# A change to a kernel

A Trainium2 kernel in raw Bass for eight cores. Each change is traced through the code before it is run; then its result is given, and at the end why.

## The inputs

From the reference program:

~~~python
kernel_name = 'mk_conv_seq_d1_conv_nchw512_6cd7ee'
_drawn_inputs = setup_inputs
def setup_inputs(seed: int = 0):
    np.random.seed(seed)
    _w = jnp.asarray
    def _rec_inputs():
        import jax
        import jax.numpy as jnp
        _gk = jax.random.key(seed)
        x = -9.26e-05 + 0.9999 * jax.random.normal(jax.random.fold_in(_gk, 1), (8, 512, 96, 96), jnp.float32)
        return x
    x = _rec_inputs()
    def _L0_conv_setup():
        import jax, jax.numpy as jnp
        import numpy as np
        C = 512
        CQK = C // 8
        key = jax.random.key(seed)
        ks = jax.random.split(key, 8)
        x = jax.random.normal(ks[0], (8, C, 96, 96), dtype=jnp.float32)
        wq = jax.random.normal(ks[1], (CQK, C), dtype=jnp.float32) * 0.02
        bq = jnp.zeros((CQK,), dtype=jnp.float32)
        wk = jax.random.normal(ks[2], (CQK, C), dtype=jnp.float32) * 0.02
        bk = jnp.zeros((CQK,), dtype=jnp.float32)
        wv = jax.random.normal(ks[3], (C, C), dtype=jnp.float32) * 0.02
        bv = jnp.zeros((C,), dtype=jnp.float32)
        gamma = jnp.ones((1,), dtype=jnp.float32) * 0.5
        return {'x': x, 'wq': wq, 'bq': bq, 'wk': wk, 'bk': bk, 'wv': wv, 'bv': bv, 'gamma': gamma}
    _L0_conv_all = _L0_conv_setup()
    _L0_conv_in = {k: v for k, v in _L0_conv_all.items() if k in ('wq', 'bq', 'wk', 'bk', 'wv', 'bv', 'gamma', )}
    del _L0_conv_all
    return {
        "x": x,
        "L0_conv_wq": _L0_conv_in["wq"],
        "L0_conv_bq": _L0_conv_in["bq"],
        "L0_conv_wk": _L0_conv_in["wk"],
        "L0_conv_bk": _L0_conv_in["bk"],
        "L0_conv_wv": _L0_conv_in["wv"],
        "L0_conv_bv": _L0_conv_in["bv"],
        "L0_conv_gamma": _L0_conv_in["gamma"],
    }
def setup_inputs(seed=0):
    import zlib
    import numpy as np
    out = dict(_drawn_inputs(seed))
    spreads = {'L0_conv_bq': (0.0, 0.299), 'L0_conv_bk': (0.0, 0.8), 'L0_conv_bv': (0.0, 0.1)}
    factors = {}
    for name, (base, spread) in spreads.items():
        noise = np.random.default_rng([zlib.crc32(name.encode()), seed]).standard_normal(out[name].shape)
        drawn = base * np.exp(spread * noise) if base else spread * noise
        out[name] = jnp.asarray(drawn.astype(out[name].dtype))
    for name, factor in factors.items():
        out[name] = (out[name] * factor).astype(out[name].dtype)
    return out
~~~

## The kernel

This version passes the check below.

~~~python
from contextlib import ExitStack
import concourse.bass as bass
from concourse import mybir
ALU = mybir.AluOpType
ACT = mybir.ActivationFunctionType
AX_X = mybir.AxisListType.X
F32 = mybir.dt.float32
F32R = mybir.dt.float32r
P = 128
def build(nc, x_cols, x_pix, x_grp, wqk_t, bqk, wv_t, bv, gamma, out):
    C, W, H = x_cols.shape
    CQK = wqk_t.shape[1] // 2
    KT = C // P
    L = H
    PIX = H * W
    LINES = 4
    UP = LINES * L
    COLS = W // LINES
    ROWS = H // LINES
    UNITS = COLS + ROWS
    TURNED = 5
    AHEAD = 5
    EARLY = 3
    FIRST = 2
    BLOCK = 32
    TERMS = 3
    assert H == W and 2 * CQK == P and C % P == 0 and W % LINES == 0 and UP <= 512 and LINES == KT == 4
    x_blocks = x_grp.rearrange("(k p) g w j -> p k (g w j)", p=P)
    x_col_blocks = x_cols.rearrange("(k p) w h -> p k (w h)", p=P)
    out_blocks = out.rearrange("(k p) g w j -> p k (g w j)", p=P)
    wv_tiles = wv_t.rearrange("(k p) c -> p k c", p=P)
    with ExitStack() as ctx:
        def sb(name, shape, dt=F32, stack=ctx):
            return stack.enter_context(nc.sbuf_tensor(name, shape, dt))
        def ps(name):
            return ctx.enter_context(nc.psum_tensor(name, [P, 512], F32))
        def sem(name):
            return ctx.enter_context(nc.semaphore(name))
        with ExitStack() as columns_only:
            wqk_hi = sb("wqk_hi", [P, KT, P], F32R, columns_only)
            wqk_lo = sb("wqk_lo", [P, KT, P], F32R, columns_only)
            x_hi = sb("x_hi", [P, KT, UP], F32R, columns_only)
            x_lo = sb("x_lo", [P, KT, UP], F32R, columns_only)
            arrivals = sb("arrivals", [P, KT * C], F32, columns_only)
            qk_line = sb("qk_line", [P, UP], F32, columns_only)
            probs_turned_odd = sb("probs_turned_odd", [L, LINES, L], F32, columns_only)
            probs_odd = sb("probs_odd", [L, LINES, L], F32, columns_only)
        wv_hi = sb("wv_hi", [P, KT, C], F32R)
        wv_lo = sb("wv_lo", [P, KT, C], F32R)
        y_hi = sb("y_hi", [P, KT, UP], F32R)
        y_lo = sb("y_lo", [P, KT, UP], F32R)
        sb("beyond_columns", [P, KT * C + 3 * UP - 2 * KT * UP])
        x_in = arrivals[:, 0:KT * UP].rearrange("p (k n) -> p k n", k=KT)
        wqk_raw = arrivals[:, KT * UP:KT * (UP + P)].rearrange("p (k c) -> p k c", k=KT)
        wv_raw = arrivals[:, :].rearrange("p (k c) -> p k c", k=KT)
        y = sb("y", [P, KT, PIX])
        qk = sb("qk", [P, PIX])
        x_early = [None] + [y[:, :, t * UP:(t + 1) * UP] for t in range(1, EARLY + 1)]
        k_line = sb("k_line", [P, UP])
        x_turned = sb("x_turned", [L, TURNED, C])
        probs_even = sb("probs_even", [L, LINES, L])
        probs_turned_even = sb("probs_turned_even", [L, LINES, L])
        small = sb("small", [P, 2 + 2 * KT + 3 * LINES])
        bqk_col = small[:, 0:1]
        gamma_col = small[:, 1:2]
        bv_col = small[:, 2:2 + KT]
        bias_col = small[:, 2 + KT:2 + 2 * KT]
        neg_max, row_sum, row_inv = [
            small[0:L, 2 + 2 * KT + LINES * n:2 + 2 * KT + LINES * (n + 1)] for n in range(3)]
        v_ps = [ps("v_ps%d" % m) for m in range(KT)]
        y_ps = [ps("y_ps0"), ps("y_ps1"), ps("y_ps2")]
        score_banks = [ps("score_bank"), v_ps[1]]
        qk_ps = [bank[:, 0:UP] for bank in (v_ps[0], y_ps[2])]
        score_ps = [bank[0:L, 0:UP].rearrange("h (j g) -> h j g", j=LINES) for bank in score_banks]
        place = [u % 2 if u <= COLS + 1 else 0 for u in range(UNITS)]
        scores_of = [score_ps[n] for n in place]
        probs_of = [[probs_even, probs_odd][n] for n in place]
        turned_of = [[probs_turned_even, probs_turned_odd][n] for n in place]
        def unit_before(u):
            return next((n for n in range(u - 1, -1, -1) if place[n] == place[u]), None)
        y_bank = [[y_ps[0], y_ps[1], v_ps[2], v_ps[3]][line % 4] if line < W else y_ps[line % 3]
                  for line in range(W + H)]
        def line_before(line):
            return next((n for n in range(line - 1, -1, -1) if y_bank[n] is y_bank[line]), None)
        def y_tile(line):
            return y_bank[line][:, 0:KT * L].rearrange("p (k g) -> p k g", k=KT)
        def y_by_group(line):
            return y_bank[line][:, 0:KT * L].rearrange("p (k g j) -> p k g j", k=KT, j=LINES)
        wqk_in, small_in = sem("wqk_in"), sem("small_in")
        wv_in = [sem("wv_in%d" % k) for k in range(KT)]
        x_arrived = [sem("x_arrived%d" % k) for k in range(KT)]
        x_early_in = [None] + [[sem("x_early_in%d_%d" % (t, k)) for k in range(KT)] for t in range(1, EARLY + 1)]
        turned_in = [sem("turned_in%d" % n) for n in range(TURNED)]
        rest_in = [sem("rest_in0"), sem("rest_in1")]
        out_stored = sem("out_stored")
        proj_done, scores_done, mix_done = sem("proj_done"), sem("scores_done"), sem("mix_done")
        y_used, v_done = sem("y_used"), sem("v_done")
        wv_hi_done = sem("wv_hi_done")
        x_hi_done, qk_out, exp_done, row_staged, y_hi_done = (
            sem("x_hi_done"), sem("qk_out"), sem("exp_done"), sem("row_staged"), sem("y_hi_done"))
        wqk_hi_done, wqk_lo_done = sem("wqk_hi_done"), sem("wqk_lo_done")
        first_x_lo_done, bias_done = sem("first_x_lo_done"), sem("bias_done")
        pad_zeroed = sem("pad_zeroed")
        max_done, inv_done, probs_done, turn_done = (
            sem("max_done"), sem("inv_done"), sem("probs_done"), sem("turn_done"))
        column_staged, out_done = sem("column_staged"), sem("out_done")
        odd_y_out, y_out = sem("odd_y_out"), sem("y_out")
        def y_taken(line):
            if line < W:
                return (odd_y_out if line % 2 else y_out), line // 2 + 1
            return y_out, W // 2 + line - W + 1
        wv_scaled, wv_lo_done = sem("wv_scaled"), sem("wv_lo_done")
        x_lo_done, y_lo_done = sem("x_lo_done"), sem("y_lo_done")
        def x_split(t, k):
            if t < FIRST:
                return first_x_lo_done, t * KT + k + 1
            return x_lo_done, (t - FIRST) * KT + k + 1
        def x_of(t):
            return x_early[t] if 1 <= t <= EARLY else x_in
        def row_pixels(row, n):
            return slice(row * W, (row + n) * W)
        def group(g):
            return row_pixels(g * LINES, LINES)
        def y_column(line):
            return y[:, :, :].rearrange("p k (g w j) -> p k g w j", w=W, j=LINES)[:, :, :, line, :]
        def y_row(row):
            return y[:, :, group(row // LINES)].rearrange("p k (w j) -> p k w j", j=LINES)[:, :, :, row % LINES]
        def by_columns(t, unit):
            return t.rearrange("p (h w) -> p w h", w=W)[:, unit * LINES:(unit + 1) * LINES, :]
        block = ctx.enter_context(nc.Block())
        @block.sync
        def _(sp):
            def load_x(t, k):
                if t >= 1:
                    before = t - 1 if t > EARLY + 1 else 0
                    sp.wait_ge(*x_split(before, k))
                sp.dma_start(x_in[:, k, :], x_col_blocks[:, k, t * UP:(t + 1) * UP]).then_inc(x_arrived[k], 16)
            def load_early_x(t, k):
                sp.dma_start(x_early[t][:, k, :], x_col_blocks[:, k, t * UP:(t + 1) * UP])\
                  .then_inc(x_early_in[t][k], 16)
            def load_turned(line):
                if line >= TURNED:
                    sp.wait_ge(mix_done, line - TURNED + 1)
                pixels = x_pix[:, line, :] if line < W else x_pix[line - W, :, :]
                sp.dma_start(x_turned[:, line % TURNED, :], pixels).then_inc(turned_in[line % TURNED], 16)
            def load_wv(k):
                sp.wait_ge(*x_split(COLS - 1, KT - 1))
                sp.dma_start(wv_raw[:, k, :], wv_tiles[:, k, :]).then_inc(wv_in[k], 16)
            def load_rest(g):
                sp.wait_ge(y_lo_done, (g + 1) * KT)
                sp.dma_start(y[:, :, group(g)], x_blocks[:, :, group(g)]).then_inc(rest_in[g % 2], 16)
            sp.dma_start(wqk_raw, wqk_t.rearrange("(k p) c -> p k c", p=P)).then_inc(wqk_in, 16)
            for k in range(KT):
                load_x(0, k)
            for k in range(KT - 1):
                load_early_x(1, k)
            sp.dma_start(bqk_col, bqk).then_inc(small_in, 16)
            sp.dma_start(bv_col, bv).then_inc(small_in, 16)
            sp.dma_start(gamma_col, gamma.to_broadcast([P, 1])).then_inc(small_in, 16)
            load_early_x(1, KT - 1)
            for k in range(KT):
                load_early_x(2, k)
            for n in range(LINES):
                load_early_x(3, n)
                load_turned(n)
            load_turned(LINES)
            for k in range(KT):
                load_x(EARLY + 1, k)
            for t in range(COLS):
                for j in range(LINES):
                    load_turned(t * LINES + j + TURNED)
                    if t == 0 and j == LINES - 1:
                        for k in range(KT):
                            load_x(AHEAD, k)
                    elif 1 <= t < COLS - AHEAD:
                        load_x(t + AHEAD, j)
                    if t + AHEAD == COLS + 1:
                        load_wv(j)
            for g in range(-2, ROWS):
                for j in range(LINES):
                    if g >= 0 and j == LINES - 1:
                        for m in range(KT):
                            if m % 2 == 1 or g == ROWS - 1:
                                ms = slice(m, m + 1) if g == ROWS - 1 else slice(m - 1, m + 1)
                                sp.wait_ge(out_done, g * KT + m + 1)
                                sp.dma_start(out_blocks[:, ms, group(g)],
                                             y[:, ms, group(g)]).then_inc(out_stored, 16)
                    line = (COLS + g + 2) * LINES + j + TURNED
                    if line < UNITS * LINES:
                        load_turned(line)
                    if g == 0 and j == 0:
                        load_rest(0)
                if 0 <= g < ROWS - 1:
                    load_rest(g + 1)
            sp.wait_ge(out_stored, 16 * (2 * (ROWS - 1) + KT))
        @block.tensor
        def _(pe):
            def project(t, ks=range(KT)):
                for k in ks:
                    if t >= 2 and k == 0:
                        pe.wait_ge(qk_out, t - 1)
                    for n, (w, xs) in enumerate([(wqk_hi, x_hi), (wqk_lo, x_hi), (wqk_hi, x_lo)]):
                        if t == 0 and k == 0 and n < TERMS - 1:
                            pe.wait_ge([wqk_hi_done, wqk_lo_done][n], 1)
                        if n == 0:
                            pe.wait_ge(x_hi_done, t * KT + k + 1)
                        if n == TERMS - 1:
                            pe.wait_ge(*x_split(t, k))
                        mm = pe.matmul(qk_ps[t % 2], w[:, k, :], xs[:, k, :], start=(k == 0 and n == 0),
                                       stop=(k == KT - 1 and n == TERMS - 1))
                    mm.then_inc(proj_done, 1)
            def scores(u):
                if u == 0:
                    pe.wait_ge(pad_zeroed, 1)
                if unit_before(u) is not None:
                    pe.wait_ge(exp_done, unit_before(u) + 1)
                if u < COLS:
                    pe.wait_ge(column_staged, u + 1)
                else:
                    pe.wait_ge(row_staged, u - COLS + 1)
                for j in range(LINES):
                    line = slice(j * L, (j + 1) * L)
                    q_over_k = qk_line[:, line] if u < COLS else qk[:, row_pixels((u - COLS) * LINES + j, 1)]
                    mm = pe.matmul(scores_of[u][:, j, :], q_over_k, k_line[:, line], start=True, stop=True)
                mm.then_inc(scores_done, 1)
            def mix(u, j):
                line = u * LINES + j
                if j == 0:
                    pe.wait_ge(turn_done, u + 1)
                pe.wait_ge(turned_in[line % TURNED], (line // TURNED + 1) * 16)
                if line_before(line) is not None:
                    pe.wait_ge(*y_taken(line_before(line)))
                for k in range(KT):
                    mm = pe.matmul(y_tile(line)[:, k, :], x_turned[:, line % TURNED, k * P:(k + 1) * P],
                                   turned_of[u][:, j, :], start=True, stop=True)
                mm.then_inc(mix_done, 1)
            def values(g, k, m):
                if g == 0 and k == 0 and m == 0:
                    pe.wait_ge(wv_hi_done, KT)
                    pe.wait_ge(wv_lo_done, KT)
                if k == 0 and g >= 1:
                    pe.wait_ge(out_done, (g - 1) * KT + m + 1)
                for n, (w, ys) in enumerate([(wv_hi, y_hi), (wv_lo, y_hi), (wv_hi, y_lo)]):
                    if m == 0 and n == 0:
                        pe.wait_ge(y_hi_done, g * KT + k + 1)
                    if m == 0 and n == TERMS - 1:
                        pe.wait_ge(y_lo_done, g * KT + k + 1)
                    mm = pe.matmul(v_ps[m][:, 0:UP], w[:, k, m * P:(m + 1) * P], ys[:, k, :],
                                   start=(k == 0 and n == 0), stop=(k == KT - 1 and n == TERMS - 1))
                if k == KT - 1:
                    mm.then_inc(v_done, 1)
                elif m == KT - 1:
                    mm.then_inc(y_used, 1)
            project(0)
            project(1, range(0, 2))
            scores(0)
            project(1, range(2, KT))
            project(2)
            for j in range(LINES):
                mix(0, j)
                if j == 0:
                    scores(1)
                else:
                    project(3, [j - 1])
            scores(2)
            project(3, [KT - 1])
            mix(1, 0)
            project(4, [0])
            mix(1, 1)
            project(4, range(1, KT))
            scores(3)
            mix(1, 2)
            mix(1, 3)
            for t in range(2, COLS):
                scores(t + 2)
                if t + 3 < COLS:
                    project(t + 3)
                for j in range(LINES):
                    mix(t, j)
            scores(COLS + 2)
            for u in range(COLS, COLS + 2):
                for j in range(LINES):
                    mix(u, j)
            for g in range(ROWS - 1):
                u = COLS + g + 2
                for k in range(KT):
                    for m in range(KT):
                        values(g, k, m)
                    if k == 0 and u + 1 < UNITS:
                        scores(u + 1)
                    if k >= 1 and u < UNITS:
                        mix(u, k - 1)
                if u < UNITS:
                    mix(u, LINES - 1)
            for m in range(KT):
                for k in range(KT):
                    values(ROWS - 1, k, m)
        @block.scalar
        def _(act):
            def split_x(t, k):
                if 1 <= t <= EARLY:
                    act.wait_ge(x_early_in[t][k], 16)
                else:
                    act.wait_ge(x_arrived[k], (t - EARLY + 1) * 16 if t > EARLY else 16)
                if t >= 1:
                    act.wait_ge(proj_done, (t - 1) * KT + k + 1)
                act.copy(x_hi[:, k, :], x_of(t)[:, k, :]).then_inc(x_hi_done, 1)
            def take_qk(t):
                act.wait_ge(proj_done, (t + 1) * KT)
                act.activation(by_columns(qk[:, :], t), qk_ps[t % 2].rearrange("p (w h) -> p w h", h=H), ACT.Identity,
                               bias=bqk_col).then_inc(qk_out, 1)
            def take_column(line):
                act.wait_ge(mix_done, line + 1)
                if line == 1:
                    act.wait_ge(*x_split(EARLY, KT - 1))
                act.copy(y_column(line), y_by_group(line)).then_inc(odd_y_out, 1)
            def split_wv(k):
                act.wait_ge(wv_scaled, k + 1)
                act.wait_ge(proj_done, COLS * KT)
                act.copy(wv_hi[:, k, :], wv_raw[:, k, :]).then_inc(wv_hi_done, 1)
            def stage_row(g):
                act.wait_ge(scores_done, COLS + g)
                act.copy(k_line[0:CQK, :], qk[CQK:P, group(g)]).then_inc(row_staged, 1)
            def exps(u):
                act.wait_ge(max_done, u + 1)
                if unit_before(u) is not None:
                    act.wait_ge(turn_done, unit_before(u) + 1)
                for j in range(LINES):
                    e = act.activation(probs_of[u][:, j, :], scores_of[u][:, j, :], ACT.Exp, bias=neg_max[:, j:j + 1],
                                       accum_out=row_sum[:, j:j + 1])
                e.then_inc(exp_done, 1)
                if COLS - 1 <= u < UNITS - 1:
                    stage_row(u + 1 - COLS)
            def split_y(g, k):
                act.wait_ge(*y_taken(W + (g + 1) * LINES - 1))
                if g >= 1 and k < KT - 1:
                    act.wait_ge(y_used, (g - 1) * (KT - 1) + k + 1)
                elif g >= 1:
                    act.wait_ge(v_done, g * KT)
                act.copy(y_hi[:, k, :], y[:, k, group(g)]).then_inc(y_hi_done, 1)
            for t in range(4):
                for k in range(KT):
                    if t == 1 and k == KT - 1:
                        act.wait_ge(small_in, 16 * 3)
                        take_qk(0)
                    split_x(t, k)
                    if t == 2 and k == 1:
                        exps(0)
                if t == 2:
                    take_qk(1)
                if t == 3:
                    take_qk(2)
                    exps(1)
            for t in range(COLS):
                if t >= 1:
                    take_column(t * LINES - 1)
                for k in range(KT):
                    if t + 4 < COLS:
                        split_x(t + 4, k)
                    if t == 0 and k == 1:
                        take_column(1)
                if t + 3 < COLS:
                    take_qk(t + 3)
                exps(t + 2)
                if t >= 1:
                    take_column(t * LINES + 1)
                if t >= COLS - 3:
                    split_wv(t - (COLS - 3))
            take_column(W - 1)
            exps(COLS + 2)
            split_wv(KT - 1)
            act.wait_ge(wv_lo_done, KT)
            for k in range(KT):
                split_y(0, k)
            for g in range(ROWS):
                u = COLS + g + 2
                for k in range(KT):
                    if g + 1 < ROWS:
                        split_y(g + 1, k)
                    if k == 0 and u + 1 < UNITS:
                        exps(u + 1)
        @block.vector
        def _(dve):
            def split_x(t, k):
                dve.wait_ge(x_hi_done, t * KT + k + 1)
                dve.tensor_tensor(x_lo[:, k, :], x_of(t)[:, k, :], x_hi[:, k, :].bitcast(F32), ALU.subtract)\
                    .then_inc(first_x_lo_done, 1)
            def stage_column(t):
                dve.wait_ge(qk_out, t + 1)
                if t >= 1:
                    dve.wait_ge(scores_done, t)
                dve.tensor_copy(qk_line[:, :].rearrange("p (w h) -> p w h", h=H), by_columns(qk[:, :], t))
                dve.tensor_copy(k_line[0:CQK, :].rearrange("p (w h) -> p w h", h=H), by_columns(qk[CQK:P, :], t))\
                   .then_inc(column_staged, 1)
            def row_max(u):
                dve.wait_ge(scores_done, u + 1)
                dve.tensor_reduce(neg_max, scores_of[u], AX_X, ALU.max, negate=True).then_inc(max_done, 1)
            def divide(u):
                dve.wait_ge(exp_done, u + 1)
                dve.reciprocal(row_inv, row_sum).then_inc(inv_done, 1)
                dve.wait_ge(inv_done, u + 1)
                dve.tensor_tensor(probs_of[u][:, :, :], probs_of[u][:, :, :],
                                  row_inv.rearrange("h (j o) -> h j o", o=1).to_broadcast([L, LINES, L]),
                                  ALU.mult).then_inc(probs_done, 1)
            def turn(u):
                if unit_before(u) is not None:
                    dve.wait_ge(mix_done, (unit_before(u) + 1) * LINES)
                dve.wait_ge(probs_done, u + 1)
                for a in range(0, L, BLOCK):
                    for b in range(0, L, BLOCK):
                        d = dve.transpose(turned_of[u][b:b + BLOCK, :, a:a + BLOCK],
                                          probs_of[u][a:a + BLOCK, :, b:b + BLOCK])
                d.then_inc(turn_done, 1)
            def take_column(line):
                dve.wait_ge(mix_done, line + 1)
                if line == 0:
                    dve.wait_ge(*x_split(EARLY, KT - 1))
                dve.tensor_copy(y_column(line), y_by_group(line)).then_inc(y_out, 1)
            def add_row(line):
                if line == W:
                    dve.wait_ge(*y_taken(W - 2))
                    dve.wait_ge(*y_taken(W - 1))
                dve.wait_ge(mix_done, line + 1)
                row = y_row(line - W)
                dve.tensor_tensor(row, y_tile(line), row, ALU.add).then_inc(y_out, 1)
            def take_output(g, m):
                if m == 0:
                    dve.wait_ge(rest_in[g % 2], (g // 2 + 1) * 16)
                dve.wait_ge(v_done, g * KT + m + 1)
                rest = y[:, m, group(g)]
                dve.scalar_tensor_tensor(out=rest, in0=v_ps[m][:, 0:UP], scalar=bias_col[:, m:m + 1], in1=rest,
                                         op0=ALU.add, op1=ALU.add).then_inc(out_done, 1)
            dve.wait_ge(wqk_in, 16)
            dve.tensor_copy(wqk_hi[:, :, :], wqk_raw).then_inc(wqk_hi_done, 1)
            dve.wait_ge(wqk_hi_done, 1)
            dve.tensor_tensor(wqk_lo[:, :, :], wqk_raw, wqk_hi[:, :, :].bitcast(F32), ALU.subtract)\
                .then_inc(wqk_lo_done, 1)
            for t in range(FIRST):
                for k in range(KT):
                    if t == 1 and k == KT - 1:
                        stage_column(0)
                    split_x(t, k)
            row_max(0)
            dve.wait_ge(small_in, 16 * 3)
            dve.tensor_scalar(bias_col, bv_col, gamma_col, 2.0, ALU.mult, ALU.mult).then_inc(bias_done, 1)
            divide(0)
            turn(0)
            stage_column(1)
            row_max(1)
            stage_column(2)
            divide(1)
            for t in range(COLS):
                if t >= 2:
                    take_column(t * LINES - 2)
                    row_max(t + 2)
                turn(t + 1)
                if t == 0:
                    take_column(0)
                if t < 2:
                    row_max(t + 2)
                if t < COLS - 3:
                    stage_column(t + 3)
                take_column(t * LINES if t >= 1 else 2)
                divide(t + 2)
            take_column(W - 2)
            row_max(COLS + 2)
            turn(COLS + 1)
            for j in range(LINES):
                if j == 2:
                    divide(COLS + 2)
                add_row(W + j)
            for j in range(LINES):
                if j == 1:
                    turn(COLS + 2)
                add_row(W + LINES + j)
            dve.wait_ge(bias_done, 1)
            for g in range(ROWS):
                u = COLS + g + 2
                if u + 1 < UNITS:
                    row_max(u + 1)
                    divide(u + 1)
                if u < UNITS:
                    add_row(u * LINES)
                    add_row(u * LINES + 1)
                for m in range(KT):
                    take_output(g, m)
                if u < UNITS:
                    add_row(u * LINES + 2)
                    add_row(u * LINES + 3)
                if u + 1 < UNITS:
                    turn(u + 1)
        @block.gpsimd
        def _(pool):
            def split_x(t, k):
                pool.wait_ge(x_hi_done, t * KT + k + 1)
                pool.tensor_tensor(x_lo[:, k, :], x_of(t)[:, k, :], x_hi[:, k, :].bitcast(F32), ALU.subtract)\
                    .then_inc(x_lo_done, 1)
            def split_y(g, k):
                pool.wait_ge(y_hi_done, g * KT + k + 1)
                if g == 0 and k == 2:
                    pool.wait_ge(mix_done, (COLS + 2) * LINES)
                pool.tensor_tensor(y_lo[:, k, :], y[:, k, group(g)], y_hi[:, k, :].bitcast(F32), ALU.subtract)\
                    .then_inc(y_lo_done, 1)
            pool.memset(k_line[CQK:P, :], 0.0).then_inc(pad_zeroed, 1)
            pool.wait_ge(pad_zeroed, 1)
            for t in range(FIRST, COLS):
                for k in range(KT):
                    split_x(t, k)
            pool.wait_ge(small_in, 16 * 3)
            for k in range(KT):
                pool.wait_ge(wv_in[k], 16)
                pool.tensor_scalar(wv_raw[:, k, :], wv_raw[:, k, :], gamma_col, None, ALU.mult).then_inc(wv_scaled, 1)
            for k in range(KT):
                pool.wait_ge(wv_hi_done, k + 1)
                pool.tensor_tensor(wv_lo[:, k, :], wv_raw[:, k, :], wv_hi[:, k, :].bitcast(F32), ALU.subtract)\
                    .then_inc(wv_lo_done, 1)
            for g in range(ROWS):
                for k in range(KT):
                    split_y(g, k)
def kernel(x, L0_conv_wq, L0_conv_bq, L0_conv_wk, L0_conv_bk, L0_conv_wv, L0_conv_bv, L0_conv_gamma):
    import numpy as np
    import concourse.bacc as bacc
    from concourse.bass_utils import run_bass_kernel_spmd
    x = np.ascontiguousarray(x)
    cores, C = x.shape[0], x.shape[1]
    H, W = x.shape[2], x.shape[3]
    by_group = x.reshape(cores, C, H // 4, 4, W).transpose(0, 1, 2, 4, 3)
    images = [{"x_cols": np.ascontiguousarray(x[b].transpose(0, 2, 1)),
               "x_pix": np.ascontiguousarray(x[b].transpose(1, 2, 0)),
               "x_grp": np.ascontiguousarray(by_group[b])} for b in range(cores)]
    shared = {
        "wqk_t": np.ascontiguousarray(np.concatenate([L0_conv_wq, L0_conv_wk]).T),
        "bqk": np.concatenate([L0_conv_bq, L0_conv_bk]).reshape(P, 1),
        "wv_t": np.ascontiguousarray(np.asarray(L0_conv_wv).T),
        "bv": np.ascontiguousarray(np.asarray(L0_conv_bv).reshape(C // P, P).T),
        "gamma": np.asarray(L0_conv_gamma).reshape(1, 1),
    }
    nc = bacc.Bacc("TRN2", target_bir_lowering=False, num_devices=cores, dynamic_dma_scratch_size=64)
    args = [nc.dram_tensor(n, a.shape, mybir.dt.from_np(a.dtype), kind="ExternalInput").ap()
            for n, a in {**images[0], **shared}.items()]
    out = nc.dram_tensor("out", by_group.shape[1:], F32, kind="ExternalOutput").ap()
    build(nc, *args, out)
    r = run_bass_kernel_spmd(nc, [{**image, **shared} for image in images], core_ids=list(range(cores)))
    outs = np.stack([r.results[b]["out"] for b in range(cores)])
    return np.ascontiguousarray(outs.transpose(0, 1, 2, 4, 3).reshape(x.shape))
~~~

## The check

Each version is built for the chip and then run in the instruction-level simulator with its race detector on. The run must end, and the outputs must be finite and agree with the reference within bounds. A version can fail by a data race, a semaphore race, a deadlock, NaN or inf, wrong values, a read of memory that it has not written, or a refusal by the build. The simulator fills memory that was never written with NaN and refuses most reads of bytes that still belong to an earlier tile.

## Change 1, to the kernel above

~~~diff
--- before.py
+++ after.py
@@ -19,10 +19,13 @@
     ROWS = H // LINES
     UNITS = COLS + ROWS
     TURNED = 5
-    AHEAD = 5
+    AHEAD = 6
     EARLY = 3
     FIRST = 2
     BLOCK = 32
+    HALF = P // 2
+    SLOTS = 6
+    TAIL = 4
     TERMS = 3
     assert H == W and 2 * CQK == P and C % P == 0 and W % LINES == 0 and UP <= 512 and LINES == KT == 4
     x_blocks = x_grp.rearrange("(k p) g w j -> p k (g w j)", p=P)
@@ -42,22 +45,22 @@
             x_hi = sb("x_hi", [P, KT, UP], F32R, columns_only)
             x_lo = sb("x_lo", [P, KT, UP], F32R, columns_only)
             arrivals = sb("arrivals", [P, KT * C], F32, columns_only)
-            qk_line = sb("qk_line", [P, UP], F32, columns_only)
             probs_turned_odd = sb("probs_turned_odd", [L, LINES, L], F32, columns_only)
             probs_odd = sb("probs_odd", [L, LINES, L], F32, columns_only)
+            x_turned_last = sb("x_turned_last", [L, C], F32, columns_only)
         wv_hi = sb("wv_hi", [P, KT, C], F32R)
         wv_lo = sb("wv_lo", [P, KT, C], F32R)
         y_hi = sb("y_hi", [P, KT, UP], F32R)
         y_lo = sb("y_lo", [P, KT, UP], F32R)
-        sb("beyond_columns", [P, KT * C + 3 * UP - 2 * KT * UP])
-        x_in = arrivals[:, 0:KT * UP].rearrange("p (k n) -> p k n", k=KT)
-        wqk_raw = arrivals[:, KT * UP:KT * (UP + P)].rearrange("p (k c) -> p k c", k=KT)
+        sb("beyond_columns", [P, KT * C + 2 * UP + C - 2 * KT * UP])
         wv_raw = arrivals[:, :].rearrange("p (k c) -> p k c", k=KT)
         y = sb("y", [P, KT, PIX])
         qk = sb("qk", [P, PIX])
+        wqk_raw = y[:, 0, (EARLY + 1) * UP:(EARLY + 1) * UP + KT * P].rearrange("p (k c) -> p k c", k=KT)
         x_early = [None] + [y[:, :, t * UP:(t + 1) * UP] for t in range(1, EARLY + 1)]
         k_line = sb("k_line", [P, UP])
-        x_turned = sb("x_turned", [L, TURNED, C])
+        qk_line = sb("qk_line", [P, UP])
+        x_turned = sb("x_turned", [L, TURNED - 1, C])
         probs_even = sb("probs_even", [L, LINES, L])
         probs_turned_even = sb("probs_turned_even", [L, LINES, L])
         small = sb("small", [P, 2 + 2 * KT + 3 * LINES])
@@ -67,6 +70,20 @@
         bias_col = small[:, 2 + KT:2 + 2 * KT]
         neg_max, row_sum, row_inv = [
             small[0:L, 2 + 2 * KT + LINES * n:2 + 2 * KT + LINES * (n + 1)] for n in range(3)]
+        def chunk(t, k):
+            return (t if t == 0 else t - EARLY) * KT + k
+        def chunk_at(n):
+            return (0 if n < KT else n // KT + EARLY), n % KT
+        x_slots = ([arrivals[:, s * UP:(s + 1) * UP] for s in range(SLOTS - 1)] + [qk_line[:, :]]
+                   + [qk[:, (COLS - TAIL + s) * UP:(COLS - TAIL + s + 1) * UP] for s in range(TAIL)])
+        x_slot, chunk_before = [], []
+        filled = [-1] * len(x_slots)
+        for n in range((COLS - EARLY) * KT):
+            free = range(len(x_slots)) if chunk_at(n)[0] <= COLS - TAIL else range(SLOTS)
+            s = min(free, key=lambda s: filled[s])
+            x_slot.append(s)
+            chunk_before.append(filled[s])
+            filled[s] = n
         v_ps = [ps("v_ps%d" % m) for m in range(KT)]
         y_ps = [ps("y_ps0"), ps("y_ps1"), ps("y_ps2")]
         score_banks = [ps("score_bank"), v_ps[1]]
@@ -82,18 +99,27 @@
                   for line in range(W + H)]
         def line_before(line):
             return next((n for n in range(line - 1, -1, -1) if y_bank[n] is y_bank[line]), None)
+        def turned_slot(line):
+            return line % TURNED if line < W + 2 * LINES else line % (TURNED - 1)
+        def turned_line_before(line):
+            return next((n for n in range(line - 1, -1, -1) if turned_slot(n) == turned_slot(line)), None)
+        def turned_fills(line):
+            return sum(turned_slot(n) == turned_slot(line) for n in range(line + 1))
+        def x_turned_of(line):
+            return x_turned_last[:, :] if turned_slot(line) == TURNED - 1 else x_turned[:, turned_slot(line), :]
         def y_tile(line):
             return y_bank[line][:, 0:KT * L].rearrange("p (k g) -> p k g", k=KT)
         def y_by_group(line):
             return y_bank[line][:, 0:KT * L].rearrange("p (k g j) -> p k g j", k=KT, j=LINES)
         wqk_in, small_in = sem("wqk_in"), sem("small_in")
         wv_in = [sem("wv_in%d" % k) for k in range(KT)]
-        x_arrived = [sem("x_arrived%d" % k) for k in range(KT)]
+        x_arrived = [sem("x_arrived%d" % s) for s in range(SLOTS + TAIL)]
         x_early_in = [None] + [[sem("x_early_in%d_%d" % (t, k)) for k in range(KT)] for t in range(1, EARLY + 1)]
         turned_in = [sem("turned_in%d" % n) for n in range(TURNED)]
         rest_in = [sem("rest_in0"), sem("rest_in1")]
         out_stored = sem("out_stored")
-        proj_done, scores_done, mix_done = sem("proj_done"), sem("scores_done"), sem("mix_done")
+        x_hi_used, proj_done = sem("x_hi_used"), sem("proj_done")
+        scores_done, mix_done = sem("scores_done"), sem("mix_done")
         y_used, v_done = sem("y_used"), sem("v_done")
         wv_hi_done = sem("wv_hi_done")
         x_hi_done, qk_out, exp_done, row_staged, y_hi_done = (
@@ -115,34 +141,33 @@
             if t < FIRST:
                 return first_x_lo_done, t * KT + k + 1
             return x_lo_done, (t - FIRST) * KT + k + 1
-        def x_of(t):
-            return x_early[t] if 1 <= t <= EARLY else x_in
-        def row_pixels(row, n):
-            return slice(row * W, (row + n) * W)
+        def x_of(t, k):
+            return x_early[t][:, k, :] if 1 <= t <= EARLY else x_slots[x_slot[chunk(t, k)]]
         def group(g):
-            return row_pixels(g * LINES, LINES)
+            return slice(g * UP, (g + 1) * UP)
         def y_column(line):
             return y[:, :, :].rearrange("p k (g w j) -> p k g w j", w=W, j=LINES)[:, :, :, line, :]
         def y_row(row):
             return y[:, :, group(row // LINES)].rearrange("p k (w j) -> p k w j", j=LINES)[:, :, :, row % LINES]
-        def by_columns(t, unit):
-            return t.rearrange("p (h w) -> p w h", w=W)[:, unit * LINES:(unit + 1) * LINES, :]
+        def by_rows(t, g):
+            return t.rearrange("p (w h) -> p h w", h=H)[:, g * LINES:(g + 1) * LINES, :]
         block = ctx.enter_context(nc.Block())
         @block.sync
         def _(sp):
             def load_x(t, k):
-                if t >= 1:
-                    before = t - 1 if t > EARLY + 1 else 0
-                    sp.wait_ge(*x_split(before, k))
-                sp.dma_start(x_in[:, k, :], x_col_blocks[:, k, t * UP:(t + 1) * UP]).then_inc(x_arrived[k], 16)
+                n = chunk(t, k)
+                if chunk_before[n] >= 0:
+                    sp.wait_ge(*x_split(*chunk_at(chunk_before[n])))
+                sp.dma_start(x_slots[x_slot[n]], x_col_blocks[:, k, t * UP:(t + 1) * UP])\
+                  .then_inc(x_arrived[x_slot[n]], 16)
             def load_early_x(t, k):
                 sp.dma_start(x_early[t][:, k, :], x_col_blocks[:, k, t * UP:(t + 1) * UP])\
                   .then_inc(x_early_in[t][k], 16)
             def load_turned(line):
-                if line >= TURNED:
-                    sp.wait_ge(mix_done, line - TURNED + 1)
+                if turned_line_before(line) is not None:
+                    sp.wait_ge(mix_done, turned_line_before(line) + 1)
                 pixels = x_pix[:, line, :] if line < W else x_pix[line - W, :, :]
-                sp.dma_start(x_turned[:, line % TURNED, :], pixels).then_inc(turned_in[line % TURNED], 16)
+                sp.dma_start(x_turned_of(line), pixels).then_inc(turned_in[turned_slot(line)], 16)
             def load_wv(k):
                 sp.wait_ge(*x_split(COLS - 1, KT - 1))
                 sp.dma_start(wv_raw[:, k, :], wv_tiles[:, k, :]).then_inc(wv_in[k], 16)
@@ -164,17 +189,17 @@
                 load_early_x(3, n)
                 load_turned(n)
             load_turned(LINES)
-            for k in range(KT):
-                load_x(EARLY + 1, k)
+            for t in range(EARLY + 1, AHEAD):
+                for k in range(KT):
+                    load_x(t, k)
             for t in range(COLS):
                 for j in range(LINES):
                     load_turned(t * LINES + j + TURNED)
-                    if t == 0 and j == LINES - 1:
-                        for k in range(KT):
-                            load_x(AHEAD, k)
-                    elif 1 <= t < COLS - AHEAD:
+                    if t + AHEAD < COLS - 2:
                         load_x(t + AHEAD, j)
-                    if t + AHEAD == COLS + 1:
+                    elif COLS - 2 <= t + AHEAD - 1 < COLS:
+                        load_x(t + AHEAD - 1, j)
+                    if t == COLS - 4:
                         load_wv(j)
             for g in range(-2, ROWS):
                 for j in range(LINES):
@@ -195,20 +220,24 @@
             sp.wait_ge(out_stored, 16 * (2 * (ROWS - 1) + KT))
         @block.tensor
         def _(pe):
+            def project_hi(t, k):
+                if t >= 2 and k == 0:
+                    pe.wait_ge(qk_out, t - 1)
+                for n, w in enumerate([wqk_hi, wqk_lo]):
+                    if t == 0 and k == 0:
+                        pe.wait_ge([wqk_hi_done, wqk_lo_done][n], 1)
+                    if n == 0:
+                        pe.wait_ge(x_hi_done, t * KT + k + 1)
+                    mm = pe.matmul(qk_ps[t % 2], w[:, k, :], x_hi[:, k, :], start=(k == 0 and n == 0), stop=False)
+                mm.then_inc(x_hi_used, 1)
+            def project_lo(t, k):
+                pe.wait_ge(*x_split(t, k))
+                pe.matmul(qk_ps[t % 2], wqk_hi[:, k, :], x_lo[:, k, :], start=False, stop=(k == KT - 1))\
+                  .then_inc(proj_done, 1)
             def project(t, ks=range(KT)):
                 for k in ks:
-                    if t >= 2 and k == 0:
-                        pe.wait_ge(qk_out, t - 1)
-                    for n, (w, xs) in enumerate([(wqk_hi, x_hi), (wqk_lo, x_hi), (wqk_hi, x_lo)]):
-                        if t == 0 and k == 0 and n < TERMS - 1:
-                            pe.wait_ge([wqk_hi_done, wqk_lo_done][n], 1)
-                        if n == 0:
-                            pe.wait_ge(x_hi_done, t * KT + k + 1)
-                        if n == TERMS - 1:
-                            pe.wait_ge(*x_split(t, k))
-                        mm = pe.matmul(qk_ps[t % 2], w[:, k, :], xs[:, k, :], start=(k == 0 and n == 0),
-                                       stop=(k == KT - 1 and n == TERMS - 1))
-                    mm.then_inc(proj_done, 1)
+                    project_hi(t, k)
+                    project_lo(t, k)
             def scores(u):
                 if u == 0:
                     pe.wait_ge(pad_zeroed, 1)
@@ -220,19 +249,21 @@
                     pe.wait_ge(row_staged, u - COLS + 1)
                 for j in range(LINES):
                     line = slice(j * L, (j + 1) * L)
-                    q_over_k = qk_line[:, line] if u < COLS else qk[:, row_pixels((u - COLS) * LINES + j, 1)]
+                    q_over_k = qk[:, (u * LINES + j) * L:(u * LINES + j + 1) * L] if u < COLS else qk_line[:, line]
                     mm = pe.matmul(scores_of[u][:, j, :], q_over_k, k_line[:, line], start=True, stop=True)
                 mm.then_inc(scores_done, 1)
             def mix(u, j):
                 line = u * LINES + j
                 if j == 0:
                     pe.wait_ge(turn_done, u + 1)
-                pe.wait_ge(turned_in[line % TURNED], (line // TURNED + 1) * 16)
+                pe.wait_ge(turned_in[turned_slot(line)], turned_fills(line) * 16)
                 if line_before(line) is not None:
                     pe.wait_ge(*y_taken(line_before(line)))
                 for k in range(KT):
-                    mm = pe.matmul(y_tile(line)[:, k, :], x_turned[:, line % TURNED, k * P:(k + 1) * P],
-                                   turned_of[u][:, j, :], start=True, stop=True)
+                    for low in range(0, P, HALF):
+                        mm = pe.matmul(y_tile(line)[low:low + HALF, k, :],
+                                       x_turned_of(line)[:, k * P + low:k * P + low + HALF],
+                                       turned_of[u][:, j, :], start=True, stop=True)
                 mm.then_inc(mix_done, 1)
             def values(g, k, m):
                 if g == 0 and k == 0 and m == 0:
@@ -274,7 +305,10 @@
             for t in range(2, COLS):
                 scores(t + 2)
                 if t + 3 < COLS:
-                    project(t + 3)
+                    for k in range(KT):
+                        project_hi(t + 3, k)
+                    for k in range(KT):
+                        project_lo(t + 3, k)
                 for j in range(LINES):
                     mix(t, j)
             scores(COLS + 2)
@@ -288,10 +322,9 @@
                         values(g, k, m)
                     if k == 0 and u + 1 < UNITS:
                         scores(u + 1)
-                    if k >= 1 and u < UNITS:
-                        mix(u, k - 1)
-                if u < UNITS:
-                    mix(u, LINES - 1)
+                    if k == 2 and u < UNITS:
+                        for j in range(LINES):
+                            mix(u, j)
             for m in range(KT):
                 for k in range(KT):
                     values(ROWS - 1, k, m)
@@ -301,14 +334,15 @@
                 if 1 <= t <= EARLY:
                     act.wait_ge(x_early_in[t][k], 16)
                 else:
-                    act.wait_ge(x_arrived[k], (t - EARLY + 1) * 16 if t > EARLY else 16)
+                    n = chunk(t, k)
+                    act.wait_ge(x_arrived[x_slot[n]], x_slot[:n + 1].count(x_slot[n]) * 16)
                 if t >= 1:
-                    act.wait_ge(proj_done, (t - 1) * KT + k + 1)
-                act.copy(x_hi[:, k, :], x_of(t)[:, k, :]).then_inc(x_hi_done, 1)
+                    act.wait_ge(x_hi_used, (t - 1) * KT + k + 1)
+                    act.wait_ge(*x_split(t - 1, k))
+                act.copy(x_hi[:, k, :], x_of(t, k)).then_inc(x_hi_done, 1)
             def take_qk(t):
                 act.wait_ge(proj_done, (t + 1) * KT)
-                act.activation(by_columns(qk[:, :], t), qk_ps[t % 2].rearrange("p (w h) -> p w h", h=H), ACT.Identity,
-                               bias=bqk_col).then_inc(qk_out, 1)
+                act.activation(qk[:, t * UP:(t + 1) * UP], qk_ps[t % 2], ACT.Identity, bias=bqk_col).then_inc(qk_out, 1)
             def take_column(line):
                 act.wait_ge(mix_done, line + 1)
                 if line == 1:
@@ -320,7 +354,11 @@
                 act.copy(wv_hi[:, k, :], wv_raw[:, k, :]).then_inc(wv_hi_done, 1)
             def stage_row(g):
                 act.wait_ge(scores_done, COLS + g)
-                act.copy(k_line[0:CQK, :], qk[CQK:P, group(g)]).then_inc(row_staged, 1)
+                if g == 0:
+                    act.wait_ge(*x_split(COLS - 1, KT - 1))
+                act.copy(qk_line[:, :].rearrange("p (j w) -> p j w", w=W), by_rows(qk[:, :], g))
+                act.copy(k_line[0:CQK, :].rearrange("p (j w) -> p j w", w=W), by_rows(qk[CQK:P, :], g))\
+                   .then_inc(row_staged, 1)
             def exps(u):
                 act.wait_ge(max_done, u + 1)
                 if unit_before(u) is not None:
@@ -352,18 +390,24 @@
                     take_qk(2)
                     exps(1)
             for t in range(COLS):
-                if t >= 1:
+                if t == 0:
+                    for k in range(KT):
+                        split_x(t + 4, k)
+                        if k == 1:
+                            take_column(1)
+                    take_qk(t + 3)
+                    exps(t + 2)
+                else:
                     take_column(t * LINES - 1)
-                for k in range(KT):
+                    exps(t + 2)
+                    if t + 3 < COLS:
+                        take_qk(t + 3)
                     if t + 4 < COLS:
-                        split_x(t + 4, k)
-                    if t == 0 and k == 1:
-                        take_column(1)
-                if t + 3 < COLS:
-                    take_qk(t + 3)
-                exps(t + 2)
-                if t >= 1:
+                        split_x(t + 4, 0)
                     take_column(t * LINES + 1)
+                    for k in range(1, KT):
+                        if t + 4 < COLS:
+                            split_x(t + 4, k)
                 if t >= COLS - 3:
                     split_wv(t - (COLS - 3))
             take_column(W - 1)
@@ -383,15 +427,15 @@
         def _(dve):
             def split_x(t, k):
                 dve.wait_ge(x_hi_done, t * KT + k + 1)
-                dve.tensor_tensor(x_lo[:, k, :], x_of(t)[:, k, :], x_hi[:, k, :].bitcast(F32), ALU.subtract)\
+                if t >= 1:
+                    dve.wait_ge(proj_done, (t - 1) * KT + k + 1)
+                dve.tensor_tensor(x_lo[:, k, :], x_of(t, k), x_hi[:, k, :].bitcast(F32), ALU.subtract)\
                     .then_inc(first_x_lo_done, 1)
             def stage_column(t):
                 dve.wait_ge(qk_out, t + 1)
                 if t >= 1:
                     dve.wait_ge(scores_done, t)
-                dve.tensor_copy(qk_line[:, :].rearrange("p (w h) -> p w h", h=H), by_columns(qk[:, :], t))
-                dve.tensor_copy(k_line[0:CQK, :].rearrange("p (w h) -> p w h", h=H), by_columns(qk[CQK:P, :], t))\
-                   .then_inc(column_staged, 1)
+                dve.tensor_copy(k_line[0:CQK, :], qk[CQK:P, t * UP:(t + 1) * UP]).then_inc(column_staged, 1)
             def row_max(u):
                 dve.wait_ge(scores_done, u + 1)
                 dve.tensor_reduce(neg_max, scores_of[u], AX_X, ALU.max, negate=True).then_inc(max_done, 1)
@@ -458,9 +502,11 @@
                     take_column(0)
                 if t < 2:
                     row_max(t + 2)
-                if t < COLS - 3:
+                if t < 2:
                     stage_column(t + 3)
                 take_column(t * LINES if t >= 1 else 2)
+                if 2 <= t < COLS - 3:
+                    stage_column(t + 3)
                 divide(t + 2)
             take_column(W - 2)
             row_max(COLS + 2)
@@ -480,24 +526,22 @@
                     row_max(u + 1)
                     divide(u + 1)
                 if u < UNITS:
-                    add_row(u * LINES)
-                    add_row(u * LINES + 1)
+                    for j in range(LINES):
+                        add_row(u * LINES + j)
                 for m in range(KT):
                     take_output(g, m)
-                if u < UNITS:
-                    add_row(u * LINES + 2)
-                    add_row(u * LINES + 3)
                 if u + 1 < UNITS:
                     turn(u + 1)
         @block.gpsimd
         def _(pool):
             def split_x(t, k):
                 pool.wait_ge(x_hi_done, t * KT + k + 1)
-                pool.tensor_tensor(x_lo[:, k, :], x_of(t)[:, k, :], x_hi[:, k, :].bitcast(F32), ALU.subtract)\
+                pool.wait_ge(proj_done, (t - 1) * KT + k + 1)
+                pool.tensor_tensor(x_lo[:, k, :], x_of(t, k), x_hi[:, k, :].bitcast(F32), ALU.subtract)\
                     .then_inc(x_lo_done, 1)
             def split_y(g, k):
                 pool.wait_ge(y_hi_done, g * KT + k + 1)
-                if g == 0 and k == 2:
+                if g == 0 and k == 1:
                     pool.wait_ge(mix_done, (COLS + 2) * LINES)
                 pool.tensor_tensor(y_lo[:, k, :], y[:, k, group(g)], y_hi[:, k, :].bitcast(F32), ALU.subtract)\
                     .then_inc(y_lo_done, 1)
~~~

### Trace

1. The hunks in order.
 - Constants: `AHEAD = 6`, `HALF = 64`, `SLOTS = 6`, `TAIL = 4`.
 - SBUF: `qk_line` leaves the overlay, `x_turned_last` enters it, `beyond_columns` is resized, `wqk_raw` moves into `y`, and `x_turned` has four lines.
 - x ring: `chunk`, `x_slots`, `x_slot`, `chunk_before`, over `arrivals`, `qk_line` and four blocks of `qk`.
 - Turned ring: five slots below line 104, then four.
 - Semaphores: ten `x_arrived`, new `x_hi_used`.
 - `qk` layout: from (h w) to (w h), with `by_rows`.
 - SP: new load schedule.
 - PE: `project` split into hi and lo; `scores` operands swapped; `mix` in two 64-column halves; row mixes all at k == 2.
 - ACT: `split_x` waits, contiguous `take_qk`, `stage_row` with two copies, reordered loop.
 - DVE and Pool: new `proj_done` waits, `stage_column` reduced and moved, `add_row` grouped, `split_y` wait moved to k == 1.

2. Space. The first overlay holds 2048+2048+6144+6144+8192+1536+1536+2048 = 29696 bytes. The second holds 8192+8192+6144+6144 plus 256 floats = 29696. The total is 29696 + 147456 (`y`) + 36864 (`qk`) + 3072 (lines) + 8192 (`x_turned`) + 3072 + 88 = 228440, below 229376. The old total is also 228440, so nothing grows.

3. Does the second overlay overwrite live bytes? `y_lo` covers 22528..28672, 1536 bytes per k. `probs_turned_odd` starts at 24576, `probs_odd` at 26112 and `x_turned_last` at 27648. Piece k=0 ends at 24064, inside `arrivals`, which `wv_lo_done` has released. Piece k=1 reaches 25600, so the wait must come at k == 1, and it does: `pool.wait_ge(mix_done, (COLS + 2) * LINES)` is 104. Odd place ends at unit 25 (lines to 103), and the last line in turned slot 4 is 99. `wv_hi` and `wv_lo` cover the wqk and x_hi/x_lo bytes; `split_wv` waits `proj_done` 96, after the last lo matmul.

4. `wqk_raw` sits at `y` k=0, columns 1536..2047; `x_early` ends at 1535. The first `y` writes, columns 0 and 1, wait `x_split(EARLY, KT - 1)`. Pool reaches that only after `proj_done` 12, which needs `wqk_lo_done`. Its readers are therefore finished.

5. The x ring by hand. Chunks 0..9 take slots 0..9, then n reuses the slot of n-10 through n=71 (t=20). From n=72 only slots 0..5 are free: 72→2 (after 62), 73→3, 74→4, 75→5, 76→0 (after 70), then n-6. `arrivals` needs 5×384 = 1920 of 2048 columns. Each refill waits `x_split` of the former chunk, and the lo subtraction itself follows the hi copy, so both readers are done. `x_slot[:n + 1].count(...) * 16` counts fills per slot, and only one fill of a slot is in flight, as the Trainium skill's DMA page asks for completion semaphores.

6. Can `take_qk(20)` overwrite an unread chunk in `qk` block 20? The last chunk in slots 6..9 is n=69 (t=20). `take_qk(20)` waits `proj_done` 84, after every chunk of t ≤ 20 was split. `qk_line` as slot 5 serves to t=23, and `stage_row(0)` waits `x_split(COLS - 1, KT - 1)`. Both reuses are ordered.

7. SP order. Loads are t=0, then 4 and 5, then 6..21 at iterations 0..15, none at 16, and 22, 23 at 17, 18: complete and ascending. At iteration t, j=3, the wait is `x_split(t+4, 1)`; ACT makes that split after `take_column(4t+1)`, and turned lines through 4t+8 are already issued. At t=17 the wait reaches (21,1), made by ACT at 17; at t=18 it reaches (22,1). `load_wv` at 20 waits (23,3), made around PE iteration 19. No cycle.

8. x_hi/x_lo reuse. ACT waits `x_hi_used` and `x_split(t - 1, k)` before rewriting x_hi; DVE and Pool wait `proj_done` `(t-1)*KT+k+1` before rewriting x_lo. Even with four hi passes first, `proj_done` is raised by lo in k order. One start clears each bank at k=0; no other group enters that bank.

9. Column loop, t=4. PE: `scores(6)`, `project_hi/lo(7)`, `mix(4)`. ACT: `take_column(15)`, `exps(6)`, `take_qk(7)`, `split_x(8,0)`, `take_column(17)`, the rest. DVE: column 14, `row_max(6)`, `turn(5)`, column 16, `stage_column(7)`, `divide(6)`. Line 18 needs 14 taken, line 19 needs 15, both early. Startup: `split_x(4,3)` needs `x_hi_used` 16 from `project(3, [KT - 1])`, after `scores(2)`, which needs `take_qk(2)` before it. This advances.

10. Orientation of `qk`. Column unit u reads block u contiguously and `stage_column` copies rows 64..127 of the same block. Rows go through `by_rows`, giving (j w) in both `qk_line` and `k_line`. The zero half of `k_line` still cancels partitions 64..127 of the stationary operand, which are now written finite values. `stage_row(g)` waits `scores_done` COLS+g, releasing both lines; `stage_row(0)` follows `take_qk(23)` through `qk_out`, `column_staged` and scores. Its increment rides the second ACT copy; the Trainium skill gives ACT a strict FIFO queue.

11. Are half-width mixes legal? Outputs start at partition 0 or 64 with 64 stationary columns and K=96. The Trainium skill allows column tiles at those starts, and column tiles may share a bank on disjoint partitions. Nothing accumulates, so each start flag is harmless. Matmuls complete in program order, so the final `mix_done` covers both halves.

12. Turned ring at the change: line 104 follows 100 in slot 0, 107 follows 103, 108 follows 104. `turned_fills` counts the mixed schedule, so the waits agree.

13. Row loop. SP issues 105..108 in g=-1; 108 waits `mix(26, 0)`, placed after `values(0, 0..2)`, which need nothing more from SP. Lines 109..111 precede the stores at g=0, and 112 then waits mix 108 at PE g=1, whose values need `out_done` 4. Those need `load_rest(0)`, issued right after line 109. Line 107 reuses the bank of 104, and DVE reaches `add_row(104)` after `divide(27)`, fed by `scores(27)` at k == 0. `take_output(0)` then follows `add_row(107)`, without needing later PE work. Later trips repeat this.

14. Weighing: no fault was found. The riskiest access is `y_lo` over `x_turned_last` and the odd probability tiles, closed by the wait at k == 1; next are the `qk` tail slots, closed by `proj_done` 84. The remaining doubt is the builder's treatment of 64-column outputs with K=96. The forecast is a pass.

Verdict before the run: it passes the check (chance of passing: 90 in 100).

### Result

The version passed the check. It also gave the right result on a Trainium2 chip.

## Why change 1 passed

A near version failed with a data race:

~~~text
RaceCondition: Single-core race (core 0)
WRITE(x_hi) without proper synchronization with prior op READ(x_hi) which is DVE instruction #3, but this WRITE is only synchronized with DVE instructions through #2.
Prior Instruction I-6051 : DVE TensorTensor wait:S[x_hi_done]>=1 out=[dt.float32r@x_lo_set:[[1536, 128], [1, 384]]] in=[dt.float32@arrivals_set:[[2048, 128], [1, 384]], dt.float32@x_hi_set:[[1536, 128], [1, 384]]] op=AluOpType.subtract  update:S[first_x_lo_done]++1
Current Instruction I-4968 : ACT TensorCopy wait:S[x_hi_used]>=1 out=[dt.float32r@x_hi_set:[[1536, 128], [1, 384]]] in=[dt.float32@y_set+384:[[36864, 128], [1, 384]]]  update:S[x_hi_done]++1
~~~

From that version to this one:

~~~diff
--- before.py
+++ after.py
@@ -339,4 +339,5 @@
                 if t >= 1:
                     act.wait_ge(x_hi_used, (t - 1) * KT + k + 1)
+                    act.wait_ge(*x_split(t - 1, k))
                 act.copy(x_hi[:, k, :], x_of(t, k)).then_inc(x_hi_done, 1)
             def take_qk(t):
~~~

The easiest break was the reuse of `x_hi`. Each chunk has two kinds of reader: the two PE matmuls in `project_hi`, and the subtraction that writes `x_lo` (DVE for t below 2, Pool after).

In the kernel before the change, ACT waited on `proj_done`. That increment came from the third matmul, which itself waited `x_split(t, k)`, so one wait covered both readers. The change splits the projection. `x_hi_used` is raised after the hi matmuls, which wait for `x_hi_done` and not for the subtraction.

The added `act.wait_ge(*x_split(t - 1, k))` covers the second reader: for t=1, k=0 it is `first_x_lo_done` at 1, raised by that subtraction.

The near version lacks exactly this line. Its message names I-4968, the ACT copy into `x_hi` with `x_hi_used>=1`, reading `y_set+384`, which is `x_early[1]` at k=0. The unordered read is I-6051, the DVE subtraction of t=0, k=0, DVE instruction #3. ACT was ordered only through #2; likely that reached it by PE's `wqk_lo_done` wait.

The rule, from the code and the message: a rewrite must be ordered after every reader, and `x_hi_used` speaks only for PE and for what PE had waited for, which leaves out the subtraction of the same chunk. The near version's chip behaviour is not run.

The trace in hindsight. Step 8 decided it, naming both waits before the `x_hi` rewrite.

Step 7, "ACT makes that split after `take_column(4t+1)`": at t=0, `split_x(4, 1)` comes before `take_column(1)`. The step also names the wrong engine there and in "made by ACT at 17": for these chunks `x_split` is a count of `x_lo_done`, which Pool raises by its subtraction. Pool waits only for ACT's copy and for the projection of the chunk one column unit earlier, so the order holds.

Step 8, "no other group enters that bank": `v_ps[0]` later takes `values`, and `y_ps[2]` row mixes such as line 98, though after the projections.

Step 13, "without needing later PE work": `take_output(0, m)` waits `v_done`, raised at k=3, after the mixes at k == 2. Those values need no output, so no cycle forms.

Step 10 infers completion of the first ACT copy from a FIFO queue; the skill pages give queue order only.

The pass settles that the build accepts 64-column outputs with K=96, and the chip run gave the right result.

To carry over. When a change moves a completion increment to an earlier matmul so a buffer can be refilled sooner, list every engine that reads the buffer and check that the refill still waits for each one the old increment covered through its own waits.
